# A change to a kernel

A Trainium2 kernel in Tile for eight cores. Each change is traced through the code before it is run; then its result is given, and at the end why.

## The inputs

From the reference program:

~~~python
kernel_name = 'mk_xattn_ffn_d1_seqx_r8_09ea27'
~~~

The reference program's inputs, by name, type and shape, before any split over the cores:

~~~text
x: bfloat16 [16, 64, 256]
ctx_2048: bfloat16 [16, 64, 256]
L0_xattn_w: bfloat16 [256]
L0_xattn_u: bfloat16 [256]
L0_ffn_gate_w: bfloat16 [256, 32]
L0_ffn_w_gate: bfloat16 [32, 256, 96]
L0_ffn_w_up: bfloat16 [32, 256, 96]
L0_ffn_w_down: bfloat16 [32, 96, 256]
~~~

## The kernel

This version passes the check below.

~~~python
import numpy as np
import concourse.bass as bass
from concourse import mybir
ALU = mybir.AluOpType
AF = mybir.ActivationFunctionType
F32 = mybir.dt.float32
BF16 = mybir.dt.bfloat16
GROUP = [list(range(8))]
def input_shard_spec():
    b = (("core_a", "core_b", "hbm"), None, None)
    return {"x": b, "ctx_2048": b}
def kernel(tc, ins, outs):
    nc = tc.nc
    out = outs[0]
    sel_np = np.zeros((8, 8), np.float32)
    for p in range(8):
        sel_np[p, :p] = 1.0
    sel_dram = nc.inline_tensor(np.repeat(sel_np[:, None, :], 128, axis=1).reshape(8 * 128, 8), name="selt")
    pid = nc.sync.partition_id()
    with tc.sbuf_pool(name="sb", bufs=1) as sb, tc.psum_pool(name="ps", bufs=1) as ps:
        def S(shape, dt, name):
            return sb.tile(shape, dt, name=name)
        x_sb = S([128, 256], BF16, "x_sb")
        ctx_sb = S([128, 256], BF16, "ctx_sb")
        w_sb = S([128, 2], BF16, "w_sb")
        u_sb = S([128, 2], BF16, "u_sb")
        gw = S([128, 2, 32], BF16, "gw")
        wg = S([128, 2, 32, 96], BF16, "wg")
        wu = S([128, 2, 32, 96], BF16, "wu")
        wd = S([128, 24, 256], BF16, "wd")
        sel = S([128, 8], F32, "sel")
        nc.sync.dma_start(out=x_sb[:], in_=ins["x"][:, :, :].rearrange("b t c -> (b t) c"))
        nc.scalar.dma_start(out=ctx_sb[:], in_=ins["ctx_2048"][:, :, :].rearrange("b t c -> (b t) c"))
        nc.gpsimd.dma_start(out=w_sb[:], in_=ins["L0_xattn_w"][:].rearrange("(j p) -> p j", j=2))
        nc.gpsimd.dma_start(out=u_sb[:], in_=ins["L0_xattn_u"][:].rearrange("(j p) -> p j", j=2))
        nc.gpsimd.dma_start(out=gw[:], in_=ins["L0_ffn_gate_w"][:, :].rearrange("(j p) e -> p j e", j=2))
        for src, dst in (("L0_ffn_w_gate", wg), ("L0_ffn_w_up", wu)):
            for j in range(2):
                eng = nc.sync if j == 0 else nc.scalar
                eng.dma_start(out=dst[:, j, :, :], in_=ins[src][:, 128 * j:128 * j + 128, :].rearrange("e p i -> p e i"))
        nc.sync.dma_start(
            out=wd[:],
            in_=ins["L0_ffn_w_down"][:, :, :].rearrange("e i h -> (e i) h").rearrange("(p j) h -> p j h", j=24),
        )
        nc.sync.dma_start(out=sel[:], in_=sel_dram[bass.ds(pid * 128, 128), :])
        idf = S([128, 128], F32, "idf")
        idb = S([128, 128], BF16, "idb")
        sut = S([128, 128], BF16, "sut")
        one = S([128, 128], BF16, "one")
        selo = S([128, 8, 128], BF16, "selo")
        eps = S([128, 1], F32, "eps")
        nc.vector.memset(eps[:], 1e-5)
        nc.gpsimd.memset(idf[:], 1.0)
        nc.gpsimd.affine_select(out=idf[:], in_=idf[:], compare_op=ALU.is_equal, fill=0.0, base=0,
                                pattern=[[-1, 128]], channel_multiplier=1)
        nc.vector.tensor_copy(idb[:], idf[:])
        nc.gpsimd.memset(one[:], 1.0)
        nc.gpsimd.affine_select(out=sut[:], in_=one[:], compare_op=ALU.is_gt, fill=0.0, base=0,
                                pattern=[[1, 128]], channel_multiplier=-1)
        nc.gpsimd.tensor_copy(selo[:], sel[:].unsqueeze(2).to_broadcast([128, 8, 128]))
        wf = S([128, 2], F32, "wf")
        uf = S([128, 2], F32, "uf")
        nc.vector.tensor_copy(wf[:], w_sb[:])
        nc.vector.tensor_copy(uf[:], u_sb[:])
        Wt, O, SS, PQ = [], [], [], []
        for j in range(2):
            t = S([128, 2, 64], F32, f"Wt{j}")
            nc.gpsimd.memset(t[:], 0.0)
            nc.vector.tensor_scalar(out=t[:], in0=t[:], scalar1=wf[:, j:j + 1], scalar2=None, op0=ALU.add)
            nc.vector.memset(t[:, :, 0:1], -1e38)
            Wt.append(t)
            O.append(S([128, 128], F32, f"O{j}"))
            t = S([128, 2, 2, 64], F32, f"SS{j}")
            nc.gpsimd.memset(t[:, :, :, 0:1], 80.0)
            SS.append(t)
            t = S([128, 2, 130], BF16, f"PQ{j}")
            nc.gpsimd.memset(t[:, :, 0:2], 0.0)
            PQ.append(t)
        def layernorm(src, dst, tag):
            st = S([128, 6], F32, "st" + tag)
            mv = S([128, 2], F32, "mv" + tag)
            ln = S([128, 1], F32, "ln" + tag)
            rstd = S([128, 1], F32, "rs" + tag)
            nc.vector.bn_stats(st[:], src)
            nc.vector.bn_aggr(mv[:], st[:])
            nc.scalar.activation(ln[:], mv[:, 1:2], AF.Ln, bias=eps[:], scale=1.0)
            nc.scalar.activation(rstd[:], ln[:], AF.Exp, bias=0.0, scale=-0.5)
            nc.vector.tensor_scalar(out=dst, in0=src, scalar1=mv[:, 0:1], scalar2=rstd[:],
                                    op0=ALU.subtract, op1=ALU.mult)
        vps = ps.tile([128, 2, 128], BF16, name="vps", tag="misc", bufs=2)
        vT = S([128, 2, 128], BF16, "vT")
        for j in range(2):
            nc.tensor.transpose(vps[:, j, :], ctx_sb[:, 128 * j:128 * j + 128], idb[:])
        nc.scalar.copy(vT[:], vps[:])
        kn = S([128, 256], F32, "kn")
        layernorm(x_sb[:], kn[:], "1")
        kps = ps.tile([128, 2, 128], F32, name="kps", tag="misc", bufs=2)
        for j in range(2):
            nc.tensor.transpose(kps[:, j, :], kn[:, 128 * j:128 * j + 128], idf[:])
        x2p = ps.tile([128, 256], F32, name="x2p", tag="x2")
        nc.tensor.matmul(x2p[:], lhsT=idb[:], rhs=x_sb[:], start=True, stop=False)
        for j in range(2):
            k = kps[:, j, :]
            nc.vector.tensor_tensor_scan(out=O[j][:], data0=Wt[j][:].rearrange("p b t -> p (b t)"), data1=k,
                                         initial=-1e38, op0=ALU.add, op1=ALU.max)
            kk = k.rearrange("p (b t) -> p b t", b=2)
            oo = O[j][:].rearrange("p (b t) -> p b t", b=2)
            for i, (sc, op) in enumerate(((wf, ALU.subtract), (uf, ALU.add))):
                nc.vector.scalar_tensor_tensor(out=SS[j][:, i, :, 1:64], in0=kk[:, :, 1:64], scalar=sc[:, j:j + 1],
                                               in1=oo[:, :, 0:63], op0=op, op1=ALU.subtract)
            s2 = SS[j][:].rearrange("p i b t -> p i (b t)")
            A = S([128, 2, 128], F32, f"A{j}")
            E = S([128, 2, 128], F32, f"E{j}")
            nc.scalar.activation(A[:], s2, AF.Exp, bias=0.0, scale=-1.0)
            nc.scalar.activation(E[:], s2, AF.Exp, bias=0.0, scale=1.0)
            A2 = S([128, 128], F32, f"A2{j}")
            V2 = S([128, 2, 128], F32, f"V2{j}")
            A1 = S([128, 128], BF16, f"A1{j}")
            V1 = S([128, 2, 128], BF16, f"V1{j}")
            nc.vector.tensor_scalar(out=A2[:], in0=A[:, 0, :], scalar1=1.0, scalar2=None, op0=ALU.min)
            nc.vector.tensor_scalar(out=V2[:, 1, :], in0=E[:, 0, :], scalar1=1.0, scalar2=None, op0=ALU.min)
            nc.vector.scalar_tensor_tensor(out=V2[:, 0, :], in0=E[:, 0, :], scalar=1.0, in1=vT[:, j, :],
                                           op0=ALU.min, op1=ALU.mult)
            nc.gpsimd.tensor_scalar(out=A1[:], in0=A[:, 1, :], scalar1=1.0, scalar2=None, op0=ALU.min)
            nc.gpsimd.tensor_scalar(out=V1[:, 1, :], in0=E[:, 1, :], scalar1=1.0, scalar2=None, op0=ALU.min)
            nc.gpsimd.tensor_tensor(out=V1[:, 0, :], in0=V1[:, 1, :], in1=vT[:, j, :], op=ALU.mult)
            for i in (1, 0):
                nc.vector.tensor_tensor_scan(out=PQ[j][:, i, 2:130], data0=A2[:], data1=V2[:, i, :],
                                             initial=0.0, op0=ALU.mult, op1=ALU.add)
            M = S([128, 2, 128], BF16, f"M{j}")
            N = S([128, 2, 128], BF16, f"N{j}")
            nc.vector.tensor_tensor(out=M[:], in0=A1[:].unsqueeze(1).to_broadcast([128, 2, 128]),
                                    in1=PQ[j][:, :, 1:129], op=ALU.mult)
            nc.vector.tensor_tensor(out=N[:], in0=M[:], in1=V1[:], op=ALU.add)
            L = S([128, 128], F32, f"L{j}")
            R = S([128, 128], BF16, f"R{j}")
            Y = S([128, 128], BF16, f"Y{j}")
            nc.scalar.activation(L[:], N[:, 1, :], AF.Ln, bias=0.0, scale=1.0)
            nc.scalar.activation(R[:], L[:], AF.Exp, bias=0.0, scale=-1.0)
            nc.vector.tensor_tensor(out=Y[:], in0=N[:, 0, :], in1=R[:], op=ALU.mult)
            nc.tensor.matmul(x2p[:, 128 * j:128 * j + 128], lhsT=Y[:], rhs=idb[:], start=False, stop=(j == 1))
        h = S([128, 256], BF16, "h")
        x2 = S([128, 256], F32, "x2")
        layernorm(x2p[:], h[:], "2")
        nc.scalar.copy(x2[:], x2p[:])
        hps = ps.tile([128, 2, 128], BF16, name="hps", tag="misc", bufs=2)
        hT = S([128, 2, 128], BF16, "hT")
        for j in range(2):
            nc.tensor.transpose(hps[:, j, :], h[:, 128 * j:128 * j + 128], idb[:])
        nc.vector.tensor_copy(hT[:], hps[:])
        lps = ps.tile([128, 32], F32, name="lps", tag="misc", bufs=2)
        for j in range(2):
            nc.tensor.matmul(lps[:], lhsT=hT[:, j, :], rhs=gw[:, j, :], start=(j == 0), stop=(j == 1))
        lg = S([128, 32], F32, "lg")
        nc.vector.tensor_copy(lg[:], lps[:])
        m8 = S([128, 8], F32, "m8")
        rep = S([128, 32], F32, "rep")
        mask = S([128, 32], BF16, "mask")
        every = S([128, 8, 32], BF16, "every")
        nc.vector.max(m8[:], lg[:])
        nc.vector.match_replace(rep[:], m8[:], lg[:], -3e38)
        nc.vector.tensor_tensor(out=mask[:], in0=rep[:], in1=lg[:], op=ALU.not_equal)
        with tc.collective(replica_groups=GROUP, shared_outs=[every[:]], sems=1) as cc:
            (recv,) = cc.sems
            inc = cc.remote_dma_broadcast_einops(every[:], mask[:], remote_sem=recv, repeat="R p f -> S p R f")
            cc.wait_inc(recv, inc, acquire=[every[:]])
        nm = S([128, 1], F32, "nm")
        ex = S([128, 32], F32, "ex")
        em = S([128, 32], F32, "em")
        sm = S([128, 1], F32, "sm")
        rs = S([128, 1], F32, "rs")
        nc.vector.tensor_scalar(out=nm[:], in0=m8[:, 0:1], scalar1=-1.0, scalar2=None, op0=ALU.mult)
        nc.scalar.activation(ex[:], lg[:], AF.Exp, bias=nm[:], scale=1.0)
        nc.vector.scalar_tensor_tensor(out=em[:], in0=ex[:], scalar=1.0, in1=mask[:], op0=ALU.mult, op1=ALU.mult,
                                       accum_out=sm[:])
        nc.vector.reciprocal(rs[:], sm[:])
        pps = ps.tile([128, 32], F32, name="pps", tag="misc", bufs=2)
        nc.tensor.matmul(pps[:], lhsT=sut[:], rhs=mask[:], start=True, stop=False)
        for r in range(8):
            nc.tensor.matmul(pps[:], lhsT=selo[:, r, :], rhs=every[:, r, :], start=False, stop=(r == 7))
        cw = S([128, 32, 4], BF16, "cw")
        nc.vector.scalar_tensor_tensor(out=cw[:], in0=pps[:].unsqueeze(2).to_broadcast([128, 32, 4]), scalar=512.0,
                                       in1=em[:].unsqueeze(2).to_broadcast([128, 32, 4]),
                                       op0=ALU.is_lt, op1=ALU.mult)
        cps = ps.tile([128, 128], F32, name="cps", tag="misc", bufs=2)
        nc.tensor.matmul(cps[:], lhsT=cw[:].rearrange("p e q -> p (e q)"), rhs=idb[:], start=True, stop=True)
        cB = S([128, 128], BF16, "cB")
        nc.vector.tensor_copy(cB[:], cps[:])
        ops = ps.tile([128, 256], F32, name="ops", tag="o")
        for g in range(6):
            gp = ps.tile([128, 4, 128], F32, name="gp", tag="g", bufs=2)
            up = ps.tile([128, 4, 128], F32, name="up", tag="u", bufs=2)
            for dst, wt in ((gp, wg), (up, wu)):
                for q in range(4):
                    jj = 4 * g + q
                    for k in range(2):
                        wap = wt[:, k, :, :].rearrange("p e i -> p (e i)")[:, jj::24]
                        nc.tensor.matmul(dst[:, q, :], lhsT=wap, rhs=hT[:, k, :], start=(k == 0), stop=(k == 1))
            sg = sb.tile([128, 4, 128], BF16, name="sg", bufs=3)
            a0 = sb.tile([128, 4, 128], BF16, name="a0", bufs=6)
            a = sb.tile([128, 4, 128], BF16, name="a", bufs=6)
            nc.scalar.activation(sg[:], gp[:], AF.Silu)
            nc.vector.tensor_tensor(out=a0[:], in0=sg[:], in1=up[:], op=ALU.mult)
            nc.vector.tensor_tensor(out=a[:], in0=a0[:], in1=cB[:].unsqueeze(1).to_broadcast([128, 4, 128]), op=ALU.mult)
            for q in range(4):
                jj = 4 * g + q
                nc.tensor.matmul(ops[:], lhsT=a[:, q, :], rhs=wd[:, jj, :], start=(jj == 0), stop=(jj == 23))
        res = S([128, 256], BF16, "res")
        nc.vector.scalar_tensor_tensor(out=res[:], in0=ops[:], scalar=rs[:], in1=x2[:], op0=ALU.mult, op1=ALU.add)
        allr = S([128, 8, 256], BF16, "allr")
        with tc.collective(replica_groups=GROUP, shared_outs=[allr[:]], sems=1) as cc:
            (recv,) = cc.sems
            inc = cc.remote_dma_broadcast_einops(allr[:], res[:], remote_sem=recv, repeat="R p f -> S p R f")
            cc.wait_inc(recv, inc, acquire=[allr[:]])
        nc.sync.dma_start(out=out[:, :, :].rearrange("(r b) t c -> (b t) r c", r=8), in_=allr[:])
~~~

## The check

Each version is built for the chip and then run in the instruction-level simulator with its race detector on. The run must end, and the outputs must be finite and agree with the reference within bounds. A version can fail by a data race, a semaphore race, a deadlock, NaN or inf, wrong values, a read of memory that it has not written, or a refusal by the build. The simulator fills memory that was never written with NaN and refuses most reads of bytes that still belong to an earlier tile. Tile gives a tile its slot at its first write; tiles of one tag take their slots in the order in which the code first writes them, while other ready work may be reordered; a deadlock over slots is found when the kernel is built.

## Change 1, to the kernel above

~~~diff
--- before.py
+++ after.py
@@ -3,12 +3,14 @@
 from concourse import mybir
 ALU = mybir.AluOpType
 AF = mybir.ActivationFunctionType
+ENG = mybir.EngineType
 F32 = mybir.dt.float32
 BF16 = mybir.dt.bfloat16
 GROUP = [list(range(8))]
 def input_shard_spec():
-    b = (("core_a", "core_b", "hbm"), None, None)
-    return {"x": b, "ctx_2048": b}
+    cores = ("core_a", "core_b", "hbm")
+    s = (cores, None, None)
+    return {"x": s, "ctx_2048": s, "L0_ffn_w_gate": s, "L0_ffn_w_up": s}
 def kernel(tc, ins, outs):
     nc = tc.nc
     out = outs[0]
@@ -16,200 +18,273 @@
     for p in range(8):
         sel_np[p, :p] = 1.0
     sel_dram = nc.inline_tensor(np.repeat(sel_np[:, None, :], 128, axis=1).reshape(8 * 128, 8), name="selt")
-    pid = nc.sync.partition_id()
     with tc.sbuf_pool(name="sb", bufs=1) as sb, tc.psum_pool(name="ps", bufs=1) as ps:
-        def S(shape, dt, name):
-            return sb.tile(shape, dt, name=name)
-        x_sb = S([128, 256], BF16, "x_sb")
-        ctx_sb = S([128, 256], BF16, "ctx_sb")
-        w_sb = S([128, 2], BF16, "w_sb")
-        u_sb = S([128, 2], BF16, "u_sb")
-        gw = S([128, 2, 32], BF16, "gw")
-        wg = S([128, 2, 32, 96], BF16, "wg")
-        wu = S([128, 2, 32, 96], BF16, "wu")
-        wd = S([128, 24, 256], BF16, "wd")
-        sel = S([128, 8], F32, "sel")
-        nc.sync.dma_start(out=x_sb[:], in_=ins["x"][:, :, :].rearrange("b t c -> (b t) c"))
-        nc.scalar.dma_start(out=ctx_sb[:], in_=ins["ctx_2048"][:, :, :].rearrange("b t c -> (b t) c"))
-        nc.gpsimd.dma_start(out=w_sb[:], in_=ins["L0_xattn_w"][:].rearrange("(j p) -> p j", j=2))
-        nc.gpsimd.dma_start(out=u_sb[:], in_=ins["L0_xattn_u"][:].rearrange("(j p) -> p j", j=2))
-        nc.gpsimd.dma_start(out=gw[:], in_=ins["L0_ffn_gate_w"][:, :].rearrange("(j p) e -> p j e", j=2))
-        for src, dst in (("L0_ffn_w_gate", wg), ("L0_ffn_w_up", wu)):
-            for j in range(2):
-                eng = nc.sync if j == 0 else nc.scalar
-                eng.dma_start(out=dst[:, j, :, :], in_=ins[src][:, 128 * j:128 * j + 128, :].rearrange("e p i -> p e i"))
-        nc.sync.dma_start(
-            out=wd[:],
-            in_=ins["L0_ffn_w_down"][:, :, :].rearrange("e i h -> (e i) h").rearrange("(p j) h -> p j h", j=24),
-        )
-        nc.sync.dma_start(out=sel[:], in_=sel_dram[bass.ds(pid * 128, 128), :])
-        idf = S([128, 128], F32, "idf")
-        idb = S([128, 128], BF16, "idb")
-        sut = S([128, 128], BF16, "sut")
-        one = S([128, 128], BF16, "one")
-        selo = S([128, 8, 128], BF16, "selo")
-        eps = S([128, 1], F32, "eps")
-        nc.vector.memset(eps[:], 1e-5)
-        nc.gpsimd.memset(idf[:], 1.0)
-        nc.gpsimd.affine_select(out=idf[:], in_=idf[:], compare_op=ALU.is_equal, fill=0.0, base=0,
-                                pattern=[[-1, 128]], channel_multiplier=1)
-        nc.vector.tensor_copy(idb[:], idf[:])
-        nc.gpsimd.memset(one[:], 1.0)
-        nc.gpsimd.affine_select(out=sut[:], in_=one[:], compare_op=ALU.is_gt, fill=0.0, base=0,
-                                pattern=[[1, 128]], channel_multiplier=-1)
-        nc.gpsimd.tensor_copy(selo[:], sel[:].unsqueeze(2).to_broadcast([128, 8, 128]))
-        wf = S([128, 2], F32, "wf")
-        uf = S([128, 2], F32, "uf")
-        nc.vector.tensor_copy(wf[:], w_sb[:])
-        nc.vector.tensor_copy(uf[:], u_sb[:])
-        Wt, O, SS, PQ = [], [], [], []
-        for j in range(2):
-            t = S([128, 2, 64], F32, f"Wt{j}")
-            nc.gpsimd.memset(t[:], 0.0)
-            nc.vector.tensor_scalar(out=t[:], in0=t[:], scalar1=wf[:, j:j + 1], scalar2=None, op0=ALU.add)
-            nc.vector.memset(t[:, :, 0:1], -1e38)
-            Wt.append(t)
-            O.append(S([128, 128], F32, f"O{j}"))
-            t = S([128, 2, 2, 64], F32, f"SS{j}")
-            nc.gpsimd.memset(t[:, :, :, 0:1], 80.0)
-            SS.append(t)
-            t = S([128, 2, 130], BF16, f"PQ{j}")
-            nc.gpsimd.memset(t[:, :, 0:2], 0.0)
-            PQ.append(t)
-        def layernorm(src, dst, tag):
-            st = S([128, 6], F32, "st" + tag)
-            mv = S([128, 2], F32, "mv" + tag)
-            ln = S([128, 1], F32, "ln" + tag)
-            rstd = S([128, 1], F32, "rs" + tag)
-            nc.vector.bn_stats(st[:], src)
-            nc.vector.bn_aggr(mv[:], st[:])
-            nc.scalar.activation(ln[:], mv[:, 1:2], AF.Ln, bias=eps[:], scale=1.0)
-            nc.scalar.activation(rstd[:], ln[:], AF.Exp, bias=0.0, scale=-0.5)
-            nc.vector.tensor_scalar(out=dst, in0=src, scalar1=mv[:, 0:1], scalar2=rstd[:],
-                                    op0=ALU.subtract, op1=ALU.mult)
-        vps = ps.tile([128, 2, 128], BF16, name="vps", tag="misc", bufs=2)
-        vT = S([128, 2, 128], BF16, "vT")
-        for j in range(2):
-            nc.tensor.transpose(vps[:, j, :], ctx_sb[:, 128 * j:128 * j + 128], idb[:])
-        nc.scalar.copy(vT[:], vps[:])
-        kn = S([128, 256], F32, "kn")
-        layernorm(x_sb[:], kn[:], "1")
-        kps = ps.tile([128, 2, 128], F32, name="kps", tag="misc", bufs=2)
-        for j in range(2):
-            nc.tensor.transpose(kps[:, j, :], kn[:, 128 * j:128 * j + 128], idf[:])
-        x2p = ps.tile([128, 256], F32, name="x2p", tag="x2")
-        nc.tensor.matmul(x2p[:], lhsT=idb[:], rhs=x_sb[:], start=True, stop=False)
-        for j in range(2):
-            k = kps[:, j, :]
-            nc.vector.tensor_tensor_scan(out=O[j][:], data0=Wt[j][:].rearrange("p b t -> p (b t)"), data1=k,
-                                         initial=-1e38, op0=ALU.add, op1=ALU.max)
-            kk = k.rearrange("p (b t) -> p b t", b=2)
-            oo = O[j][:].rearrange("p (b t) -> p b t", b=2)
-            for i, (sc, op) in enumerate(((wf, ALU.subtract), (uf, ALU.add))):
-                nc.vector.scalar_tensor_tensor(out=SS[j][:, i, :, 1:64], in0=kk[:, :, 1:64], scalar=sc[:, j:j + 1],
-                                               in1=oo[:, :, 0:63], op0=op, op1=ALU.subtract)
-            s2 = SS[j][:].rearrange("p i b t -> p i (b t)")
-            A = S([128, 2, 128], F32, f"A{j}")
-            E = S([128, 2, 128], F32, f"E{j}")
-            nc.scalar.activation(A[:], s2, AF.Exp, bias=0.0, scale=-1.0)
-            nc.scalar.activation(E[:], s2, AF.Exp, bias=0.0, scale=1.0)
-            A2 = S([128, 128], F32, f"A2{j}")
-            V2 = S([128, 2, 128], F32, f"V2{j}")
-            A1 = S([128, 128], BF16, f"A1{j}")
-            V1 = S([128, 2, 128], BF16, f"V1{j}")
-            nc.vector.tensor_scalar(out=A2[:], in0=A[:, 0, :], scalar1=1.0, scalar2=None, op0=ALU.min)
-            nc.vector.tensor_scalar(out=V2[:, 1, :], in0=E[:, 0, :], scalar1=1.0, scalar2=None, op0=ALU.min)
-            nc.vector.scalar_tensor_tensor(out=V2[:, 0, :], in0=E[:, 0, :], scalar=1.0, in1=vT[:, j, :],
-                                           op0=ALU.min, op1=ALU.mult)
-            nc.gpsimd.tensor_scalar(out=A1[:], in0=A[:, 1, :], scalar1=1.0, scalar2=None, op0=ALU.min)
-            nc.gpsimd.tensor_scalar(out=V1[:, 1, :], in0=E[:, 1, :], scalar1=1.0, scalar2=None, op0=ALU.min)
-            nc.gpsimd.tensor_tensor(out=V1[:, 0, :], in0=V1[:, 1, :], in1=vT[:, j, :], op=ALU.mult)
-            for i in (1, 0):
-                nc.vector.tensor_tensor_scan(out=PQ[j][:, i, 2:130], data0=A2[:], data1=V2[:, i, :],
-                                             initial=0.0, op0=ALU.mult, op1=ALU.add)
-            M = S([128, 2, 128], BF16, f"M{j}")
-            N = S([128, 2, 128], BF16, f"N{j}")
-            nc.vector.tensor_tensor(out=M[:], in0=A1[:].unsqueeze(1).to_broadcast([128, 2, 128]),
-                                    in1=PQ[j][:, :, 1:129], op=ALU.mult)
-            nc.vector.tensor_tensor(out=N[:], in0=M[:], in1=V1[:], op=ALU.add)
-            L = S([128, 128], F32, f"L{j}")
-            R = S([128, 128], BF16, f"R{j}")
-            Y = S([128, 128], BF16, f"Y{j}")
-            nc.scalar.activation(L[:], N[:, 1, :], AF.Ln, bias=0.0, scale=1.0)
-            nc.scalar.activation(R[:], L[:], AF.Exp, bias=0.0, scale=-1.0)
-            nc.vector.tensor_tensor(out=Y[:], in0=N[:, 0, :], in1=R[:], op=ALU.mult)
-            nc.tensor.matmul(x2p[:, 128 * j:128 * j + 128], lhsT=Y[:], rhs=idb[:], start=False, stop=(j == 1))
-        h = S([128, 256], BF16, "h")
-        x2 = S([128, 256], F32, "x2")
-        layernorm(x2p[:], h[:], "2")
-        nc.scalar.copy(x2[:], x2p[:])
-        hps = ps.tile([128, 2, 128], BF16, name="hps", tag="misc", bufs=2)
-        hT = S([128, 2, 128], BF16, "hT")
-        for j in range(2):
-            nc.tensor.transpose(hps[:, j, :], h[:, 128 * j:128 * j + 128], idb[:])
-        nc.vector.tensor_copy(hT[:], hps[:])
-        lps = ps.tile([128, 32], F32, name="lps", tag="misc", bufs=2)
-        for j in range(2):
-            nc.tensor.matmul(lps[:], lhsT=hT[:, j, :], rhs=gw[:, j, :], start=(j == 0), stop=(j == 1))
-        lg = S([128, 32], F32, "lg")
-        nc.vector.tensor_copy(lg[:], lps[:])
-        m8 = S([128, 8], F32, "m8")
-        rep = S([128, 32], F32, "rep")
-        mask = S([128, 32], BF16, "mask")
-        every = S([128, 8, 32], BF16, "every")
-        nc.vector.max(m8[:], lg[:])
-        nc.vector.match_replace(rep[:], m8[:], lg[:], -3e38)
-        nc.vector.tensor_tensor(out=mask[:], in0=rep[:], in1=lg[:], op=ALU.not_equal)
-        with tc.collective(replica_groups=GROUP, shared_outs=[every[:]], sems=1) as cc:
-            (recv,) = cc.sems
-            inc = cc.remote_dma_broadcast_einops(every[:], mask[:], remote_sem=recv, repeat="R p f -> S p R f")
-            cc.wait_inc(recv, inc, acquire=[every[:]])
-        nm = S([128, 1], F32, "nm")
-        ex = S([128, 32], F32, "ex")
-        em = S([128, 32], F32, "em")
-        sm = S([128, 1], F32, "sm")
-        rs = S([128, 1], F32, "rs")
-        nc.vector.tensor_scalar(out=nm[:], in0=m8[:, 0:1], scalar1=-1.0, scalar2=None, op0=ALU.mult)
-        nc.scalar.activation(ex[:], lg[:], AF.Exp, bias=nm[:], scale=1.0)
-        nc.vector.scalar_tensor_tensor(out=em[:], in0=ex[:], scalar=1.0, in1=mask[:], op0=ALU.mult, op1=ALU.mult,
-                                       accum_out=sm[:])
-        nc.vector.reciprocal(rs[:], sm[:])
-        pps = ps.tile([128, 32], F32, name="pps", tag="misc", bufs=2)
-        nc.tensor.matmul(pps[:], lhsT=sut[:], rhs=mask[:], start=True, stop=False)
-        for r in range(8):
-            nc.tensor.matmul(pps[:], lhsT=selo[:, r, :], rhs=every[:, r, :], start=False, stop=(r == 7))
-        cw = S([128, 32, 4], BF16, "cw")
-        nc.vector.scalar_tensor_tensor(out=cw[:], in0=pps[:].unsqueeze(2).to_broadcast([128, 32, 4]), scalar=512.0,
-                                       in1=em[:].unsqueeze(2).to_broadcast([128, 32, 4]),
-                                       op0=ALU.is_lt, op1=ALU.mult)
-        cps = ps.tile([128, 128], F32, name="cps", tag="misc", bufs=2)
-        nc.tensor.matmul(cps[:], lhsT=cw[:].rearrange("p e q -> p (e q)"), rhs=idb[:], start=True, stop=True)
-        cB = S([128, 128], BF16, "cB")
-        nc.vector.tensor_copy(cB[:], cps[:])
-        ops = ps.tile([128, 256], F32, name="ops", tag="o")
-        for g in range(6):
-            gp = ps.tile([128, 4, 128], F32, name="gp", tag="g", bufs=2)
-            up = ps.tile([128, 4, 128], F32, name="up", tag="u", bufs=2)
-            for dst, wt in ((gp, wg), (up, wu)):
-                for q in range(4):
-                    jj = 4 * g + q
-                    for k in range(2):
-                        wap = wt[:, k, :, :].rearrange("p e i -> p (e i)")[:, jj::24]
-                        nc.tensor.matmul(dst[:, q, :], lhsT=wap, rhs=hT[:, k, :], start=(k == 0), stop=(k == 1))
-            sg = sb.tile([128, 4, 128], BF16, name="sg", bufs=3)
-            a0 = sb.tile([128, 4, 128], BF16, name="a0", bufs=6)
-            a = sb.tile([128, 4, 128], BF16, name="a", bufs=6)
-            nc.scalar.activation(sg[:], gp[:], AF.Silu)
-            nc.vector.tensor_tensor(out=a0[:], in0=sg[:], in1=up[:], op=ALU.mult)
-            nc.vector.tensor_tensor(out=a[:], in0=a0[:], in1=cB[:].unsqueeze(1).to_broadcast([128, 4, 128]), op=ALU.mult)
+        wh = [sb.tile([128, 4, 8, 192], BF16, name=f"wh{i}") for i in range(2)]
+        every = sb.tile([128, 8, 32], BF16, name="every")
+        allr = sb.tile([128, 8, 256], BF16, name="allr")
+        with tc.manual_schedule(engines={ENG.PE, ENG.Activation, ENG.DVE, ENG.Pool, ENG.SP}):
+            with tc.collective(replica_groups=GROUP, shared_outs=[wh[0][:], wh[1][:], every[:], allr[:]],
+                               sems=4) as cc:
+                body(tc, nc, ins, out, sel_dram, sb, ps, cc, wh, every, allr)
+def body(tc, nc, ins, out, sel_dram, sb, ps, cc, wh, every, allr):
+    def S(shape, dt, name):
+        return sb.tile(shape, dt, name=name)
+    def P(shape, dt, name, tag="misc", bufs=2):
+        return ps.tile(shape, dt, name=name, tag=tag, bufs=bufs)
+    V, A_, G, T, SP = nc.vector, nc.scalar, nc.gpsimd, nc.tensor, nc.sync
+    x_sb = S([128, 256], BF16, "x_sb")
+    ctx_sb = S([128, 256], BF16, "ctx_sb")
+    w_sb = S([128, 2], BF16, "w_sb")
+    u_sb = S([128, 2], BF16, "u_sb")
+    gw = S([128, 2, 32], BF16, "gw")
+    ws = [S([128, 2, 2, 4, 48], BF16, f"ws{i}") for i in range(2)]
+    wd = [S([128, 12, 256], BF16, f"wd{i}") for i in range(2)]
+    sel = S([128, 8], F32, "sel")
+    def load_shard(eng, src, gu, h):
+        for k in range(2):
+            eng.dma_start(out=ws[h][:, gu, k, :, :],
+                          in_=ins[src][:, 128 * k:128 * k + 128, 48 * h:48 * h + 48].rearrange("e p i -> p e i"))
+    def load_down(eng, h):
+        src = ins["L0_ffn_w_down"][:, :, :].rearrange("e (q h j) c -> e q h j c", q=4, h=2, j=12)
+        eng.dma_start(out=wd[h][:], in_=src[:, :, h, :, :].rearrange("e q j c -> (e q) j c"))
+    A_.dma_start(out=ctx_sb[:], in_=ins["ctx_2048"][:, :, :].rearrange("b t c -> (b t) c"))
+    SP.dma_start(out=x_sb[:], in_=ins["x"][:, :, :].rearrange("b t c -> (b t) c"))
+    load_shard(SP, "L0_ffn_w_gate", 0, 0)
+    load_shard(A_, "L0_ffn_w_up", 1, 0)
+    SP.dma_start(out=w_sb[:], in_=ins["L0_xattn_w"][:].rearrange("(j p) -> p j", j=2))
+    SP.dma_start(out=u_sb[:], in_=ins["L0_xattn_u"][:].rearrange("(j p) -> p j", j=2))
+    load_shard(SP, "L0_ffn_w_gate", 0, 1)
+    load_shard(SP, "L0_ffn_w_up", 1, 1)
+    SP.dma_start(out=gw[:], in_=ins["L0_ffn_gate_w"][:, :].rearrange("(j p) e -> p j e", j=2))
+    pid = SP.partition_id()
+    SP.dma_start(out=sel[:], in_=sel_dram[bass.ds(pid * 128, 128), :])
+    A_.preload_act_table_set("natural_log_exp_and_others")
+    z = S([128, 256], BF16, "z")
+    idf = S([128, 128], F32, "idf")
+    idb = S([128, 128], BF16, "idb")
+    sut = S([128, 128], BF16, "sut")
+    one = S([128, 128], BF16, "one")
+    selo = S([128, 8, 128], BF16, "selo")
+    eps = S([128, 1], F32, "eps")
+    V.memset(z[:], 0.0)
+    V.memset(eps[:], 1e-5)
+    G.memset(idf[:], 1.0)
+    G.affine_select(out=idf[:], in_=idf[:], compare_op=ALU.is_equal, fill=0.0, base=0,
+                    pattern=[[-1, 128]], channel_multiplier=1)
+    V.tensor_copy(idb[:], idf[:])
+    Wt, O, SS, PQ = [], [], [], []
+    for j in range(2):
+        Wt.append(S([128, 2, 64], F32, f"Wt{j}"))
+        O.append(S([128, 128], F32, f"O{j}"))
+        t = S([128, 2, 64], F32, f"SS{j}")
+        G.memset(t[:, :, 0:1], 1e30)
+        SS.append(t)
+        t = S([128, 2, 130], BF16, f"PQ{j}")
+        G.memset(t[:, :, 0:2], 0.0)
+        PQ.append(t)
+    G.memset(one[:], 1.0)
+    G.affine_select(out=sut[:], in_=one[:], compare_op=ALU.is_gt, fill=0.0, base=0,
+                    pattern=[[1, 128]], channel_multiplier=-1)
+    for j in range(2):
+        G.tensor_copy(Wt[j][:], w_sb[:, j:j + 1].unsqueeze(2).to_broadcast([128, 2, 64]))
+        G.memset(Wt[j][:, :, 0:1], -1e38)
+    uw = S([128, 2], F32, "uw")
+    nuw = S([128, 2], F32, "nuw")
+    G.tensor_tensor(out=uw[:], in0=u_sb[:], in1=w_sb[:], op=ALU.add)
+    G.tensor_scalar(out=nuw[:], in0=uw[:], scalar1=-1.0, scalar2=None, op0=ALU.mult)
+    incs = [None] * 2
+    sems = cc.sems
+    for h in range(2):
+        incs[h] = cc.remote_dma_broadcast_einops(
+            wh[h][:], ws[h][:].rearrange("p g k e i -> p (g k) (e i)"), remote_sem=sems[h],
+            repeat="R p a f -> S p a R f")
+        cc.wait_inc(sems[h], incs[h], acquire=[wh[h][:]])
+    ops = P([128, 256], F32, "ops", tag="o", bufs=1)
+    def warm(n):
+        for _ in range(n):
+            T.matmul(ops[:], lhsT=z[:, 0:128], rhs=z[:], start=True, stop=True)
+    class LN:
+        def __init__(self, src, tag):
+            self.src, self.tag = src, tag
+            self.st = S([128, 6], F32, "st" + tag)
+            self.mv = S([128, 2], F32, "mv" + tag)
+            self.ln = S([128, 1], F32, "ln" + tag)
+            self.rstd = S([128, 1], F32, "rs" + tag)
+        def stats(self):
+            V.bn_stats(self.st[:], self.src)
+            V.bn_aggr(self.mv[:], self.st[:])
+            A_.activation(self.ln[:], self.mv[:, 1:2], AF.Ln, bias=eps[:], scale=1.0)
+            A_.activation(self.rstd[:], self.ln[:], AF.Exp, bias=0.0, scale=-0.5)
+        def norm(self, dst, src):
+            V.tensor_scalar(out=dst, in0=src, scalar1=self.mv[:, 0:1], scalar2=self.rstd[:],
+                            op0=ALU.subtract, op1=ALU.mult)
+    cols = [slice(0, 128), slice(128, 256)]
+    ln1 = LN(x_sb[:], "1")
+    ln1.stats()
+    vps = P([128, 2, 128], BF16, "vps")
+    vT = S([128, 2, 128], BF16, "vT")
+    for j in range(2):
+        T.transpose(vps[:, j, :], ctx_sb[:, cols[j]], idb[:])
+    A_.copy(vT[:], vps[:])
+    kn = S([128, 256], F32, "kn")
+    ln1.norm(kn[:], x_sb[:])
+    kps = P([128, 2, 128], F32, "kps")
+    for j in range(2):
+        T.transpose(kps[:, j, :], kn[:, cols[j]], idf[:])
+    x2p = P([128, 256], F32, "x2p", tag="x2", bufs=1)
+    T.matmul(x2p[:], lhsT=idb[:], rhs=x_sb[:], start=True, stop=False)
+    def btv(ap):
+        return ap.rearrange("p (b t) -> p b t", b=2)
+    X = [S([128, 4, 128], BF16, f"X{j}") for j in range(2)]
+    C = [S([128, 4, 128], BF16, f"C{j}") for j in range(2)]
+    V1 = [S([128, 128], BF16, f"V1{j}") for j in range(2)]
+    V2 = [S([128, 128], BF16, f"V2{j}") for j in range(2)]
+    M = [S([128, 2, 128], BF16, f"M{j}") for j in range(2)]
+    N = [S([128, 2, 128], BF16, f"N{j}") for j in range(2)]
+    L = [S([128, 128], F32, f"L{j}") for j in range(2)]
+    R = [S([128, 128], BF16, f"R{j}") for j in range(2)]
+    Y = [S([128, 128], BF16, f"Y{j}") for j in range(2)]
+    def scan_o(j):
+        V.tensor_tensor_scan(out=O[j][:], data0=Wt[j][:].rearrange("p b t -> p (b t)"), data1=kps[:, j, :],
+                             initial=-1e38, op0=ALU.add, op1=ALU.max)
+    def gap(j):
+        V.scalar_tensor_tensor(out=SS[j][:, :, 1:64], in0=btv(kps[:, j, :])[:, :, 1:64], scalar=w_sb[:, j:j + 1],
+                               in1=btv(O[j][:])[:, :, 0:63], op0=ALU.subtract, op1=ALU.subtract)
+    def exps(j, first):
+        s = SS[j][:].rearrange("p b t -> p (b t)")
+        if first:
+            A_.activation(X[j][:, 0, :], s, AF.Exp, bias=0.0, scale=-1.0)
+            A_.activation(X[j][:, 1, :], s, AF.Exp, bias=0.0, scale=1.0)
+        else:
+            A_.activation(X[j][:, 2, :], s, AF.Exp, bias=nuw[:, j:j + 1], scale=-1.0)
+            A_.activation(X[j][:, 3, :], s, AF.Exp, bias=uw[:, j:j + 1], scale=1.0)
+    def clamp(j, first):
+        r = slice(0, 2) if first else slice(2, 4)
+        V.tensor_scalar(out=C[j][:, r, :], in0=X[j][:, r, :], scalar1=1.0, scalar2=None, op0=ALU.min)
+        dst, e = (V2, 1) if first else (V1, 3)
+        G.tensor_tensor(out=dst[j][:], in0=C[j][:, e, :], in1=vT[:, j, :], op=ALU.mult)
+    def scan_q(j):
+        V.tensor_tensor_scan(out=PQ[j][:, 1, 2:130], data0=C[j][:, 0, :], data1=C[j][:, 1, :],
+                             initial=0.0, op0=ALU.mult, op1=ALU.add)
+    def scan_p(j):
+        V.tensor_tensor_scan(out=PQ[j][:, 0, 2:130], data0=C[j][:, 0, :], data1=V2[j][:],
+                             initial=0.0, op0=ALU.mult, op1=ALU.add)
+    def mix(j):
+        V.tensor_tensor(out=M[j][:], in0=C[j][:, 2, :].unsqueeze(1).to_broadcast([128, 2, 128]),
+                        in1=PQ[j][:, :, 1:129], op=ALU.mult)
+        V.tensor_tensor(out=N[j][:, 1, :], in0=M[j][:, 1, :], in1=C[j][:, 3, :], op=ALU.add)
+        V.tensor_tensor(out=N[j][:, 0, :], in0=M[j][:, 0, :], in1=V1[j][:], op=ALU.add)
+        A_.activation(L[j][:], N[j][:, 1, :], AF.Ln, bias=0.0, scale=1.0)
+        A_.activation(R[j][:], L[j][:], AF.Exp, bias=0.0, scale=-1.0)
+    def fin(j):
+        V.tensor_tensor(out=Y[j][:], in0=N[j][:, 0, :], in1=R[j][:], op=ALU.mult)
+        T.matmul(x2p[:, cols[j]], lhsT=Y[j][:], rhs=idb[:], start=False, stop=(j == 1))
+    scan_o(0)
+    gap(0)
+    exps(0, True)
+    scan_o(1)
+    gap(1)
+    exps(1, True)
+    clamp(0, True)
+    scan_q(0)
+    clamp(1, True)
+    scan_p(0)
+    exps(0, False)
+    exps(1, False)
+    clamp(0, False)
+    scan_q(1)
+    scan_p(1)
+    clamp(1, False)
+    mix(0)
+    mix(1)
+    warm(14)
+    fin(0)
+    fin(1)
+    h = S([128, 256], BF16, "h")
+    x2 = S([128, 256], F32, "x2")
+    ln2 = LN(x2p[:], "2")
+    ln2.stats()
+    ln2.norm(h[:], x2p[:])
+    A_.copy(x2[:], x2p[:])
+    hps = P([128, 2, 128], BF16, "hps")
+    hT = S([128, 2, 128], BF16, "hT")
+    warm(6)
+    for j in range(2):
+        T.transpose(hps[:, j, :], h[:, cols[j]], idb[:])
+    V.tensor_copy(hT[:], hps[:])
+    lps = P([128, 32], F32, "lps")
+    for j in range(2):
+        T.matmul(lps[:], lhsT=hT[:, j, :], rhs=gw[:, j, :], start=(j == 0), stop=(j == 1))
+    m8 = S([128, 8], F32, "m8")
+    rep = S([128, 32], F32, "rep")
+    mask = S([128, 32], BF16, "mask")
+    nm = S([128, 1], F32, "nm")
+    ex = S([128, 32], F32, "ex")
+    em = S([128, 32], F32, "em")
+    sm = S([128, 1], F32, "sm")
+    rs = S([128, 1], F32, "rs")
+    V.max(m8[:], lps[:])
+    V.tensor_scalar(out=nm[:], in0=m8[:, 0:1], scalar1=-1.0, scalar2=None, op0=ALU.mult)
+    A_.activation(ex[:], lps[:], AF.Exp, bias=nm[:], scale=1.0)
+    V.match_replace(rep[:], m8[:], lps[:], -3e38)
+    V.tensor_tensor(out=mask[:], in0=rep[:], in1=lps[:], op=ALU.not_equal)
+    inc = cc.remote_dma_broadcast_einops(every[:], mask[:], remote_sem=sems[2], repeat="R p f -> S p R f")
+    cc.wait_inc(sems[2], inc, acquire=[every[:]])
+    G.tensor_copy(selo[:], sel[:].unsqueeze(2).to_broadcast([128, 8, 128]))
+    for i in range(2):
+        load_down(SP, i)
+    V.scalar_tensor_tensor(out=em[:], in0=ex[:], scalar=1.0, in1=mask[:], op0=ALU.mult, op1=ALU.mult,
+                           accum_out=sm[:])
+    V.reciprocal(rs[:], sm[:])
+    acts = []
+    def gate_up(g):
+        gp = P([128, 4, 128], F32, "gp", tag="g")
+        up = P([128, 4, 128], F32, "up", tag="u")
+        for gu, dst in ((0, gp), (1, up)):
             for q in range(4):
-                jj = 4 * g + q
-                nc.tensor.matmul(ops[:], lhsT=a[:, q, :], rhs=wd[:, jj, :], start=(jj == 0), stop=(jj == 23))
-        res = S([128, 256], BF16, "res")
-        nc.vector.scalar_tensor_tensor(out=res[:], in0=ops[:], scalar=rs[:], in1=x2[:], op0=ALU.mult, op1=ALU.add)
-        allr = S([128, 8, 256], BF16, "allr")
-        with tc.collective(replica_groups=GROUP, shared_outs=[allr[:]], sems=1) as cc:
-            (recv,) = cc.sems
-            inc = cc.remote_dma_broadcast_einops(allr[:], res[:], remote_sem=recv, repeat="R p f -> S p R f")
-            cc.wait_inc(recv, inc, acquire=[allr[:]])
-        nc.sync.dma_start(out=out[:, :, :].rearrange("(r b) t c -> (b t) r c", r=8), in_=allr[:])
+                hh, jj = divmod(4 * g + q, 12)
+                for k in range(2):
+                    wap = wh[hh][:, 2 * gu + k, :, :].rearrange("p r f -> p (r f)")[:, jj::12]
+                    T.matmul(dst[:, q, :], lhsT=wap, rhs=hT[:, k, :], start=(k == 0), stop=(k == 1))
+        sg = sb.tile([128, 4, 128], BF16, name="sg", bufs=3)
+        a0 = sb.tile([128, 4, 128], BF16, name="a0", bufs=6)
+        A_.activation(sg[:], gp[:], AF.Silu)
+        V.tensor_tensor(out=a0[:], in0=sg[:], in1=up[:], op=ALU.mult)
+        acts.append(a0)
+    a_s = {}
+    def scale(g):
+        a = sb.tile([128, 4, 128], BF16, name="a", bufs=6)
+        V.tensor_tensor(out=a[:], in0=acts[g][:], in1=cB[:].unsqueeze(1).to_broadcast([128, 4, 128]), op=ALU.mult)
+        a_s[g] = a
+    def down(g):
+        for q in range(4):
+            jj = 4 * g + q
+            hh, r = divmod(jj, 12)
+            T.matmul(ops[:], lhsT=a_s[g][:, q, :], rhs=wd[hh][:, r, :], start=(jj == 0), stop=(jj == 23))
+    for g in range(3):
+        gate_up(g)
+    pps = P([128, 32], F32, "pps")
+    T.matmul(pps[:], lhsT=sut[:], rhs=mask[:], start=True, stop=False)
+    for r in range(8):
+        T.matmul(pps[:], lhsT=selo[:, r, :], rhs=every[:, r, :], start=False, stop=(r == 7))
+    cw = S([128, 32, 4], BF16, "cw")
+    V.scalar_tensor_tensor(out=cw[:], in0=pps[:].unsqueeze(2).to_broadcast([128, 32, 4]), scalar=512.0,
+                           in1=em[:].unsqueeze(2).to_broadcast([128, 32, 4]), op0=ALU.is_lt, op1=ALU.mult)
+    cps = P([128, 128], F32, "cps")
+    T.matmul(cps[:], lhsT=cw[:].rearrange("p e q -> p (e q)"), rhs=idb[:], start=True, stop=True)
+    cB = S([128, 128], BF16, "cB")
+    V.tensor_copy(cB[:], cps[:])
+    gate_up(3)
+    scale(0)
+    gate_up(4)
+    scale(1)
+    gate_up(5)
+    for g in range(2, 6):
+        scale(g)
+    for g in range(6):
+        down(g)
+    res = S([128, 256], BF16, "res")
+    V.scalar_tensor_tensor(out=res[:], in0=ops[:], scalar=rs[:], in1=x2[:], op0=ALU.mult, op1=ALU.add)
+    inc = cc.remote_dma_broadcast_einops(allr[:], res[:], remote_sem=sems[3], repeat="R p f -> S p R f")
+    cc.wait_inc(sems[3], inc, acquire=[allr[:]])
+    SP.dma_start(out=out[:, :, :].rearrange("(r b) t c -> (b t) r c", r=8), in_=allr[:])
~~~

### Trace

1. The hunks in order.
 - Header: `ENG` is added. `input_shard_spec` now also shards `L0_ffn_w_gate` and `L0_ffn_w_up` on axis 0, so each core holds 4 of 32 experts.
 - Setup: tiles `wh[0..1]` [128,4,8,192], `every` and `allr`, one manual schedule over five engines, and one collective with four semaphores.
 - Loads: `ws[h]` [128,2,2,4,48], `wd[h]` [128,12,256], and `w_sb`, `u_sb` and `gw` moved from the GpSimd queue to SP.
 - Constants: `z`; `Wt` built by a broadcast copy; `SS` reduced to one row with a filler of 1e30 instead of 80; `uw`, `nuw`.
 - Broadcasts: two of weights (sems 0, 1), one of the mask (sem 2), one of the result (sem 3).
 - Scan: `X`, `C`, `V1`, `V2` in bf16, and `exps` with bias.
 - FFN: `warm` writes to `ops`; `gate_up`, `scale`, `down` with the intermediate axis split by half.

2. PSUM. Tags are `o` 1, `misc` 2, `x2` 1, `g` 2, `u` 2, which is eight banks, each tile at most 2 KiB. The misc order is vps, kps, hps, lps, pps, cps. hps takes the slot of vps, whose reader is `A_.copy(vT[:], vps[:])`. lps takes the slot of kps, whose last reader is `gap(1)`. pps follows hps, read by `V.tensor_copy(hT[:], hps[:])`. cps follows lps, read last by the `not_equal`. Every reader is issued before its slot is wanted, so there is no cycle.

3. `warm` writes `ops` with `start=True` and zeros from `z`, which `V.memset(z[:], 0.0)` fills. Does that spoil the final sum? `down(0)` at jj=0 has `start=True` over the same 256 columns; the Trainium skill's PSUM page says this clears the bank's bits and overwrites. jj runs 0 to 23 and stops at 23, so the sum starts clean.

4. Deadlock under program order. PE runs `gate_up` 0, 1, 2, then pps, cps, `gate_up` 3, 4, 5, then all `down`. For g=2 the gp/up slots of g=0 are released by `sg` and `a0` of g=0, which precede cw on DVE. For g=3, slot 1 is freed by `a0` of g=1, also earlier. DVE's cw needs pps, whose PE work reads `sut`, the mask, `selo` and `every`. `a` and `a0` have 6 buffers for 6 trips and `sg` has 3, so nothing circles. The queue that carries `wait_inc` is not printed. The weight waits depend on the senders' `ws` loads and on other work written before them, and the mask wait on work written before it.

5. Semaphores: `sems[0]` to `sems[3]` each carry one broadcast and one wait. No two streams share a count.

6. Operands. `gap` has in0 in PSUM and in1 in SBUF. `match_replace` and `not_equal` have one PSUM tensor each. GpSimd's operands `w_sb`, `C`, `vT` and `sel` are all in SBUF. The bf16 pointer scalar `w_sb[:, j:j + 1]` is allowed on VectorE per the skill. `nuw` and `uw` are written by G before `exps(j, False)`.

7. Scan algebra. The old second row was k + u − O; the new one is (k − w − O) + (u + w), which is the same. The exponent signs match: `nuw` with scale −1, `uw` with scale +1. `C[2]` replaces A1 and `C[3]` replaces the old V1 row 1. `PQ[j][:, :, 1:129]` supplies the previous state, and columns 0:2 are zeroed.

8. The 1e30 filler: does it poison anything? At t=0, exp(−1e30) is 0, which resets the state. exp(+1e30) is far above the fp32 range and would leave inf in `X[:,1,0]` and `X[:,3,0]`. `clamp` takes min with 1.0, giving 1, before any product; there is no inf·0 and no inf − inf. Downstream is therefore finite. Whether an inf inside `X` alone is reported cannot be read from the lines, so it stays a lesser suspicion.

9. Weight indices on the gate side. `ws[h]` loads `48 * h:48 * h + 48`, so inner position i' means intermediate index 48h + i'. The broadcast puts rank r's (e i) block in `wh[h][:, a, r, :]`; the flat (r f) position is 48·E + i' with E = 4r + e, 0 to 31. `[:, jj::12]` takes 1536/12 = 128 columns; column 4E + q holds i' = 12q + jj. The rows of `gp` are therefore (E, q) with intermediate index 48h + 12q + jj. This agrees with `cw` laid out as (e q), q=4, so the shape and the expert weighting are right.

10. Weight indices on the down side. `load_down` reads `"e (q h j) c -> e q h j c", q=4, h=2, j=12`, so the intermediate index is 24q + 12h + j, and `wd[h]` row 4E + q, slot j holds that one. `down` contracts `a_s[g][:, q, :]` against `wd[hh][:, r, :]` with the same hh and r.
 - First, jj=0, hh=0, r=0: the gate rows are 0, 12, 24, 36; the wd rows are 0, 24, 48, 72. Only q=0 agrees.
 - Middle, jj=12, hh=1, r=0: gate 48, 60, 72, 84; wd 12, 36, 60, 84. Only q=3 agrees.
 - Last, jj=23, hh=1, r=11: gate 59, 71, 83, 95; wd 23, 47, 71, 95. Again only q=3 agrees.

 In general 48h + 12q = 24q + 12h needs q = 3h.

11. Does a later permutation repair this? `wh` is read only in `gate_up`, `wd` only in `down`, and nothing reorders `a`. The old code used stride 24 on both sides (`jj::24` and `(p j)` with j=24), i = 24q + jj, which agreed. Now three quarters of the hidden units meet another unit's down row.

12. The remaining places. `load_shard` writes all of `ws[h]`: gu 0 and 1, k 0 and 1. Both halves of `wd` are loaded before `down`. The `res` broadcast fills `allr` before the output store.

13. Weighing. The crossed index between gate/up and down holds on every schedule and produces finite but scrambled FFN output. The overflow in `X` would come earlier only if an intermediate inf counts, and it is clamped. The forecast is finite, wrong values from the FFN term.

Verdict before the run: it gives wrong values (chance of passing: 4 in 100).

### Result

The version produced NaN or inf.

~~~text
concourse.bass_interp.WorkerFailure: Worker process crashed during simulation: 2 (exit code 1), 3 (exit code 1), 4 (exit code 1), 5 (exit code 1), 6 (exit code 1), 8 (exit code 1)
Worker 2 raised bass_rust.NonfiniteError: dt.float32@SS0_150_set:[[128, 128], [1, 128]]_acted has 256 nonfinite elements, 1.5625%
(The other workers' errors are in this exception's `raised`, and on stderr.)
~~~

## Trying a fix

Step 8: the message's 256 elements of `SS0` are 128 partitions times the two t=0 fillers 1e30, exponentiated with scale +1, before `clamp`. A filler under 88 even after `uw` is one cure. Step 10's crossed halves remain; `load_shard` must take 24q + 12h + j, since (e q) then still merges in `load_down`.

~~~diff
--- before.py
+++ after.py
@@ -43,6 +43,8 @@
     def load_shard(eng, src, gu, h):
         for k in range(2):
-            eng.dma_start(out=ws[h][:, gu, k, :, :],
-                          in_=ins[src][:, 128 * k:128 * k + 128, 48 * h:48 * h + 48].rearrange("e p i -> p e i"))
+            for q in range(4):
+                lo = 24 * q + 12 * h
+                eng.dma_start(out=ws[h][:, gu, k, :, 12 * q:12 * q + 12],
+                              in_=ins[src][:, 128 * k:128 * k + 128, lo:lo + 12].rearrange("e p i -> p e i"))
     def load_down(eng, h):
         src = ins["L0_ffn_w_down"][:, :, :].rearrange("e (q h j) c -> e q h j c", q=4, h=2, j=12)
@@ -78,5 +80,5 @@
         O.append(S([128, 128], F32, f"O{j}"))
         t = S([128, 2, 64], F32, f"SS{j}")
-        G.memset(t[:, :, 0:1], 1e30)
+        G.memset(t[:, :, 0:1], 60.0)
         SS.append(t)
         t = S([128, 2, 130], BF16, f"PQ{j}")
~~~

exp(60) is about 1e26 and stays finite with any bias `uw` below 28; exp(-60) is about 1e-26, still a reset. Gate row (E, q) at slot jj now holds 24q + 12h + jj, as the down rows do, and four slices of 12 fill all 48 columns. Risks are the larger number of short DMAs, and the bf16 decays in the scan, whose rounding the NaN may have hidden. Chance of passing: 82 in 100.

The patched version passed the check.

The version passes, so the two hunks together clear the NaN check and the value check; neither was run alone, nor the patched version on a chip. Both faults are cured, with no order added. Given up are 48-element source runs: `load_shard` issues 32 DMAs of 12-element runs instead of 8. The cause's "`load_shard` must take 24q + 12h + j" is too strong: `load_down` could take 48h + 12q + j in separate DMAs.

## Why change 1 failed

The rule is the check's own: an activation result with nonfinite elements stops the run, whatever a later instruction makes of it. The reported call is likely the second of `exps(0, True)`. Before the change the filler was 80.0, whose exp is finite.

The second rule is that a contraction must pair equal hidden units; the old stride of 24 on both sides did.

On a chip only the checker objects to this inf, since `clamp` turns it into 1 before any product.

The trace in hindsight. Step 8 is the step that went wrong. It found the inf, then set it aside: "Whether an inf inside `X` alone is reported cannot be read from the lines, so it stays a lesser suspicion." Step 13 discounted the inf because it is clamped; its forecast and the verdict of wrong values are false as to the kind of failure. The check lists NaN or inf as a failure of its own, and the scan stage comes before any output can be compared, so the inf ranks first. Step 8 also names only column 0 of rows 1 and 3 of `X`; each row has two such columns, 0 and 64, one per block.

Step 4 left open which queue carries `wait_inc`. It executes nothing here; later accesses to the acquired buffers wait.

The second fault, steps 10 and 11, recounts correctly: agreement only for q = 3h. In the patched version the gate rows hold 24q + 12h + jj, as the down rows do. No run shows the wrong values that the crossed index alone would give.

To carry over. When a change raises a filler constant or moves a clamp behind an exponential, compute each activation's own result at the filler for both signs of scale: an inf that is clamped one instruction later already fails this check.
